# A change to a kernel

A Trainium2 kernel in Tile for eight cores. Each change is traced through the code before it is run; then its result is given, and at the end why.

## The inputs

From the reference program:

~~~python
kernel_name = 'mk_seq_postln_d1_jaxref_r4_c38f5d'
~~~

The reference program's inputs, by name, type and shape, before any split over the cores:

~~~text
L0_attn_q: bfloat16 [8, 1024, 256]
L0_attn_in_proj_weight: bfloat16 [768, 256]
L0_attn_in_proj_bias: bfloat16 [768]
L0_attn_out_w: bfloat16 [256, 256]
L0_attn_out_b: bfloat16 [256]
L0_attn_rel_pe: bfloat16 [129, 16]
L0_ffn_w1: bfloat16 [1024, 256]
L0_ffn_b1: bfloat16 [1024]
L0_ffn_w2: bfloat16 [256, 1024]
L0_ffn_b2: bfloat16 [256]
~~~

## The kernel

This version passes the check below. Lines that stand in the diff are not repeated here, as marked.

~~~python
from concourse import bass, mybir
BF = mybir.dt.bfloat16
F32 = mybir.dt.float32
# ... lines 4 to 12 stand in the diff
    nc = tc.nc
    out = outs[0]
    x_d = ins["L0_attn_q"]
    from contextlib import ExitStack
# ... lines 17 to 55 stand in the diff
                                fill=1.0, base=0, channel_multiplier=1)
        hm = cst.tile([128, 8], F32, name="hm")
        nc.gpsimd.memset(hm[:], 1.0)
        nc.gpsimd.affine_select(out=hm[:], in_=hm[:], pattern=[[-16, 8]], compare_op=ALU.is_ge,
# ... lines 60 to 65 stand in the diff
            nc.gpsimd.affine_select(out=rs[:], in_=rs[:], pattern=[[-16, 2], [0, 8], [-1, 16]],
                                    compare_op=ALU.not_equal, fill=1.0, base=-32 * rg, channel_multiplier=1)
        m8 = cst.tile([128, 32, 8], BF, name="m8")
        nc.gpsimd.memset(m8[:], 1.0)
        nc.gpsimd.affine_select(out=m8[:], in_=m8[:], pattern=[[0, 32], [-16, 8]], compare_op=ALU.is_ge,
                                fill=0.0, base=0, channel_multiplier=1)
        nc.gpsimd.affine_select(out=m8[:], in_=m8[:], pattern=[[0, 32], [16, 8]], compare_op=ALU.is_ge,
                                fill=0.0, base=15, channel_multiplier=-1)
        seld = cst.tile([128, 4, 32], BF, name="seld")
# ... lines 75 to 198 stand in the diff
        al1 = cst.tile([128, 8], F32, name="al1")
        al2 = cst.tile([128, 2], F32, name="al2")
# ... lines 201 to 327 stand in the diff
            for t in range(2):
                nc.vector.bn_stats(out=st[:, t, :], in_=src[:, t, :])
            for t in range(2):
                nc.vector.bn_aggr(out=mv[:, t, :], in_=st[:, t, :])
            ve = wrk.tile([128, 2], F32, tag="ve", name="ve")
            rstd = wrk.tile([128, 2], F32, tag="rstd", name="rstd")
            nc.gpsimd.tensor_scalar(out=ve[:], in0=mv[:, :, 1], scalar1=EPS, scalar2=None, op0=ALU.add)
            nc.gpsimd.tensor_tensor(out=rstd[:], in0=ve[:], in1=halfc[:], op=ALU.pow)
# ... lines 336 to 392 stand in the diff
~~~

## The check

Each version is built for the chip and then run in the instruction-level simulator with its race detector on. The run must end, and the outputs must be finite and agree with the reference within bounds. A version can fail by a data race, a semaphore race, a deadlock, NaN or inf, wrong values, a read of memory that it has not written, or a refusal by the build. The simulator fills memory that was never written with NaN and refuses most reads of bytes that still belong to an earlier tile. Tile gives a tile its slot at its first write; tiles of one tag take their slots in the order in which the code first writes them, while other ready work may be reordered; a deadlock over slots is found when the kernel is built. The race detector takes semaphore waits and drains, with what follows from them, as order. Queue order serves between TensorE's matmuls and transposes, except in the row-tile case below; on another engine it does not order a compute instruction's write after an earlier compute instruction's read, whatever the distance. It also counts as data races, when nothing orders them, two engines on one PSUM bank and 32-partition quadrant, reads included; two matmuls from different row tiles of one tiling mode into one bank and quadrant; and two Pool instructions in which different Q7 cores both read or both write the same 16 partitions, the cores being counted from each operand's start partition. A wait on an engine's compute instruction covers its earlier compute instructions. Most reads of SBUF or PSUM bytes last written under another tensor's name are refused, padding included.

## Change 1, to the kernel above

~~~diff
--- before.py
+++ after.py
@@ -4,9 +4,11 @@
 ACT = mybir.ActivationFunctionType
 ALU = mybir.AluOpType
 AX = mybir.AxisListType
+ET = mybir.EngineType
 NCH = 4
 EPS = 1e-5
 SHIFT = 32.0
+LAG = 3
 def input_shard_spec():
     return {"L0_attn_q": (("core_a", "core_b", "hbm"), None, None)}
 def kernel(tc, ins, outs):
@@ -17,39 +19,42 @@
     with ExitStack() as ctx:
         cst = ctx.enter_context(tc.tile_pool(name="cst", bufs=1))
         wrk = ctx.enter_context(tc.tile_pool(name="wrk", bufs=2))
-        ppool = ctx.enter_context(tc.tile_pool(name="pp", bufs=5))
+        ppool = ctx.enter_context(tc.tile_pool(name="pp", bufs=6))
         ps = ctx.enter_context(tc.tile_pool(name="ps", bufs=3, space=bass.MemoryType.PSUM))
         pso = ctx.enter_context(tc.tile_pool(name="pso", bufs=1, space=bass.MemoryType.PSUM))
+        ctx.enter_context(tc.manual_schedule(engines={ET.PE, ET.Activation, ET.DVE, ET.Pool, ET.SP}))
+        def S(dt=F32, shape=(128, 2, 512)):
+            return ps.tile(list(shape), dt, tag="S", name="S")
+        def MI(dt=F32, shape=(128, 512)):
+            return pso.tile(list(shape), dt, tag="MI", name="MI")
         xn_t = cst.tile([128, 8, 256], BF, name="xn_t")
         xr = x_d[:, :, :].rearrange("o (t p) e -> p (o t) e", p=128)
         win = cst.tile([128, 6, 256], BF, name="win")
         wr = ins["L0_attn_in_proj_weight"][:, :].rearrange("(t p) e -> p t e", p=128)
+        bin_d = ins["L0_attn_in_proj_bias"]
+        pe_d = ins["L0_attn_rel_pe"]
+        binq = cst.tile([128, 6], BF, name="binq")
+        pe2 = cst.tile([2, 8, 16], BF, name="pe2")
+        pe_n = cst.tile([128, 16], BF, name="pe_n")
+        bv = cst.tile([128, 256], BF, name="bv")
+        wo_n = cst.tile([128, 2, 256], BF, name="wo_n")
+        w1_n = cst.tile([128, 8, 256], BF, name="w1_n")
+        w2_n = cst.tile([128, 2, 1024], BF, name="w2_n")
+        b1 = cst.tile([128, 8], BF, name="b1")
+        b2 = cst.tile([128, 256], BF, name="b2")
+        wo_p = cst.tile([128, 2, 16, 32], BF, name="wo_p")
+        nc.scalar.dma_start(out=win[:, 0:3:2, :], in_=wr[:, 0:3:2, :])
         nc.sync.dma_start(out=xn_t[:, 0:4, :], in_=xr[:, 0:4, :])
-        nc.scalar.dma_start(out=win[:], in_=wr)
         nc.sync.dma_start(out=xn_t[:, 4:8, :], in_=xr[:, 4:8, :])
-        binq = cst.tile([128, 6], BF, name="binq")
-        bin_d = ins["L0_attn_in_proj_bias"]
         nc.scalar.dma_start(out=binq[:], in_=bin_d[:].rearrange("(t p) -> p t", p=128), allow_slow_non_contiguous=True)
-        pe_d = ins["L0_attn_rel_pe"]
-        edge = cst.tile([128, 2], BF, name="edge")
-        for i, r in enumerate((0, 128)):
-            for h in range(8):
-                nc.gpsimd.dma_start(out=edge[16 * h:16 * h + 16, i:i + 1],
-                                    in_=pe_d[r:r + 1, :].rearrange("o d -> d o"), allow_slow_non_contiguous=True)
-        pe_n = cst.tile([128, 16], BF, name="pe_n")
-        nc.scalar.dma_start(out=pe_n[:], in_=pe_d[0:128, :])
-        bv = cst.tile([128, 256], BF, name="bv")
-        nc.scalar.dma_start(out=bv[:], in_=bin_d[512:768].partition_broadcast(128))
-        wo_n = cst.tile([128, 2, 256], BF, name="wo_n")
-        nc.sync.dma_start(out=wo_n[:], in_=ins["L0_attn_out_w"][:, :].rearrange("(t p) e -> p t e", p=128))
-        w1_n = cst.tile([128, 8, 256], BF, name="w1_n")
-        nc.sync.dma_start(out=w1_n[:], in_=ins["L0_ffn_w1"][:, :].rearrange("(t p) e -> p t e", p=128))
-        w2_n = cst.tile([128, 2, 1024], BF, name="w2_n")
-        nc.sync.dma_start(out=w2_n[:], in_=ins["L0_ffn_w2"][:, :].rearrange("(t p) e -> p t e", p=128))
-        b1 = cst.tile([128, 8], BF, name="b1")
-        nc.sync.dma_start(out=b1[:], in_=ins["L0_ffn_b1"][:].rearrange("(t p) -> p t", p=128), allow_slow_non_contiguous=True)
-        b2 = cst.tile([128, 256], BF, name="b2")
-        nc.sync.dma_start(out=b2[:], in_=ins["L0_ffn_b2"][:].partition_broadcast(128))
+        for i in range(2):
+            nc.scalar.dma_start(out=pe2[i:i + 1, :, :], in_=pe_d[128 * i:128 * i + 1, :].unsqueeze(1).to_broadcast([1, 8, 16]))
+        nc.sync.dma_start(out=pe_n[:], in_=pe_d[0:128, :])
+        nc.sync.dma_start(out=win[:, 4:6, :], in_=wr[:, 4:6, :])
+        nc.sync.dma_start(out=bv[:], in_=bin_d[512:768].partition_broadcast(128))
+        nc.sync.dma_start(out=win[:, 1:4:2, :], in_=wr[:, 1:4:2, :])
+        zt = cst.tile([128, 512], BF, name="zt")
+        nc.vector.memset(zt[:], 0.0)
         ident = cst.tile([128, 128], BF, name="ident")
         nc.gpsimd.memset(ident[:], 0.0)
         nc.gpsimd.affine_select(out=ident[:], in_=ident[:], pattern=[[-1, 128]], compare_op=ALU.not_equal,
@@ -60,6 +65,9 @@
                                 fill=0.0, base=0, channel_multiplier=1)
         nc.gpsimd.affine_select(out=hm[:], in_=hm[:], pattern=[[16, 8]], compare_op=ALU.is_ge,
                                 fill=0.0, base=15, channel_multiplier=-1)
+        vaug = cst.tile([128, 8, 16, 32], BF, name="vaug")
+        nc.vector.memset(vaug[:], 0.0)
+        nc.vector.memset(vaug[:, :, :, 16:17], 1.0)
         rs = cst.tile([128, 2, 8, 16], BF, name="rs")
         nc.gpsimd.memset(rs[:], 0.0)
         for rg in range(4):
@@ -75,124 +83,86 @@
         nc.gpsimd.memset(seld[:], 0.0)
         nc.gpsimd.affine_select(out=seld[:], in_=seld[:], pattern=[[-32, 4], [0, 32]], compare_op=ALU.not_equal,
                                 fill=1.0, base=-16, channel_multiplier=1)
-        vaug = cst.tile([128, 8, 16, 32], BF, name="vaug")
-        nc.gpsimd.memset(vaug[:], 0.0)
-        nc.gpsimd.memset(vaug[:, :, :, 16:17], 1.0)
-        def S(dt=F32, shape=(128, 2, 512)):
-            return ps.tile(list(shape), dt, tag="S", name="S")
-        def MI(dt=F32, shape=(128, 512)):
-            return pso.tile(list(shape), dt, tag="MI", name="MI")
-        def after(a, b):
-            tc.add_manual_dep(a.ins, b.ins.name, mybir.DependencyInfo(mybir.DependencyClass.NoSync, mybir.DependencyReason.DATA),
-                              reason="psum accumulation flags")
-        def chain(mms):
-            for a, b in zip(mms[1:], mms[:-1]):
-                after(a, b)
+        halfc = cst.tile([128, 2], F32, name="halfc")
+        nc.gpsimd.memset(halfc[:], -0.5)
+        nc.gpsimd.memset(wo_p[:], 0.0)
+        nc.sync.dma_start(out=wo_n[:], in_=ins["L0_attn_out_w"][:, :].rearrange("(t p) e -> p t e", p=128))
+        nc.gpsimd.tensor_copy(out=wo_p[:, :, :, 0:16], in_=wo_n[:].rearrange("p t (h d) -> p t h d", d=16))
+        warm = MI()
+        for _ in range(8):
+            nc.tensor.matmul(warm[:], lhsT=zt[:, 0:128], rhs=zt[:], start=True, stop=True)
         winT = cst.tile([128, 2, 768], BF, name="winT")
+        winT4 = winT[:].rearrange("p k (t j) -> p k t j", j=128)
         xT = cst.tile([128, 2, 1024], BF, name="xT")
-        def tr_win(ts):
-            t_ = S(BF, (128, 2048))
-            for n, t in enumerate(ts):
-                for k in range(2):
-                    nc.tensor.transpose(t_[:, (k * len(ts) + n) * 128:(k * len(ts) + n + 1) * 128],
-                                        win[:, t, k * 128:(k + 1) * 128], ident[:])
+        qT = [cst.tile([128, 1024], BF, name=f"qT{h}") for h in range(2)]
+        kT = [[cst.tile([128, 1024], BF, name=f"kT{h}_{v}") for v in range(3)] for h in range(2)]
+        wt = cst.tile([128, 376], BF, name="wt")
+        pepad = cst.tile([16, 392], BF, name="pepad")
+        kb = cst.tile([128, 2, 3], F32, name="kb")
+        qbs, qbds, onorm = {}, {}, {}
+        def tr_win(ts, t_, ev):
             for k in range(2):
                 for n, t in enumerate(ts):
-                    o = (k * len(ts) + n) * 128
-                    nc.scalar.copy(out=winT[:, k, t * 128:(t + 1) * 128], in_=t_[:, o:o + 128])
+                    o = (k * 2 + n) * 128
+                    nc.tensor.transpose(t_[:, o:o + 128], win[:, t, k * 128:(k + 1) * 128], ident[:])
+            d = ts[1] - ts[0]
+            ev(out=winT4[:, :, ts[0]:ts[1] + 1:d, :], in_=t_[:, 0:512].rearrange("p (k n j) -> p k n j", k=2, n=2))
         def tr_x(th):
             t_ = S(BF, (128, 2048))
             for k in range(2):
                 for n in range(4):
                     o = (k * 4 + n) * 128
                     nc.tensor.transpose(t_[:, o:o + 128], xn_t[:, th * 4 + n, k * 128:(k + 1) * 128], ident[:])
+                ev = (nc.vector.tensor_copy, nc.scalar.copy)[k]
+                ev(out=xT[:, k, th * 512:(th + 1) * 512], in_=t_[:, k * 512:(k + 1) * 512])
+        def proj(t, n, dst):
             for k in range(2):
-                nc.vector.tensor_copy(out=xT[:, k, th * 512:(th + 1) * 512], in_=t_[:, k * 512:(k + 1) * 512])
-        tr_win((0, 2))
+                nc.tensor.matmul(dst, lhsT=winT[:, k, t * 128:(t + 1) * 128],
+                                 rhs=xT[:, k, n * 512:(n + 1) * 512], start=(k == 0), stop=(k == 1))
+        def q_evac(h, n, src):
+            nc.vector.tensor_scalar(out=qT[h][:, n * 512:(n + 1) * 512], in0=src,
+                                    scalar1=binq[:, h:h + 1], scalar2=0.25, op0=ALU.add, op1=ALU.mult)
+        def mkqbd(c, h):
+            q_ = wrk.tile([128, 8, 256], BF, tag="qbd", name="qbd", bufs=3)
+            qbds[(c, h)] = q_
+            for g in range(8):
+                nc.vector.tensor_scalar(out=q_[:, g, :], in0=qT[h][:, c * 256:(c + 1) * 256], scalar1=hm[:, g:g + 1],
+                                        scalar2=None, op0=ALU.mult)
+        def mkqb(c, h, rg):
+            if rg == 0:
+                qbs[(c, h)] = wrk.tile([128, 8, 256], BF, tag="qb", name="qb", bufs=3)
+            p_ = MI()
+            for pp in range(2):
+                nc.tensor.matmul(p_[:, pp * 256:(pp + 1) * 256],
+                                 lhsT=rs[32 * rg:32 * rg + 32, pp, :, :].rearrange("p a b -> p (a b)"),
+                                 rhs=qT[h][32 * rg:32 * rg + 32, c * 256:(c + 1) * 256], start=True, stop=True)
+            m8b = m8[:].rearrange("p a b -> p (a b)").unsqueeze(1).to_broadcast([128, 2, 256])
+            nc.vector.tensor_tensor(out=qbs[(c, h)][:, 2 * rg:2 * rg + 2, :], in0=p_[:].rearrange("p (a i) -> p a i", a=2),
+                                    in1=m8b, op=ALU.mult)
+        t_ = S(BF, (128, 2048))
+        tr_win((0, 2), t_, nc.scalar.copy)
         tr_x(0)
         tr_x(1)
-        qT = [cst.tile([128, 1024], BF, name=f"qT{h}") for h in range(2)]
-        kT = [[cst.tile([128, 1024], BF, name=f"kT{h}_{v}") for v in range(3)] for h in range(2)]
-        qbd = [cst.tile([128, 8, 1024], BF, name=f"qbd{h}") for h in range(2)]
-        qbs = {}
-        kb = cst.tile([128, 2, 3], F32, name="kb")
+        e_ = MI()
+        nc.tensor.matmul(e_[:, 0:2], lhsT=pe2[:].rearrange("p h d -> p (h d)"), rhs=ident[0:2, 0:2], start=True, stop=True)
+        edge = cst.tile([128, 2], F32, name="edge")
+        nc.vector.tensor_copy(out=edge[:], in_=e_[:, 0:2])
         for h in range(2):
             nc.vector.tensor_copy(out=kb[:, h, 0:1], in_=binq[:, 2 + h:3 + h])
             for v in range(2):
                 nc.vector.tensor_tensor(out=kb[:, h, 1 + v:2 + v], in0=binq[:, 2 + h:3 + h], in1=edge[:, v:v + 1], op=ALU.add)
-        def proj(t, dst):
-            p_ = S()
-            for n in range(2):
-                for k in range(2):
-                    nc.tensor.matmul(p_[:, n, :], lhsT=winT[:, k, t * 128:(t + 1) * 128],
-                                     rhs=xT[:, k, n * 512:(n + 1) * 512], start=(k == 0), stop=(k == 1))
-            return p_
-        def projq(h):
-            p_ = proj(h, None)
-            nc.vector.tensor_scalar(out=qT[h][:], in0=p_[:].rearrange("p a b -> p (a b)"),
-                                    scalar1=binq[:, h:h + 1], scalar2=0.25, op0=ALU.add, op1=ALU.mult)
-        def projk(h):
-            p_ = proj(2 + h, None)
-            for v in (0, 1, 2):
-                e = nc.scalar if v == 0 else nc.vector
-                if v == 0:
-                    nc.scalar.activation(out=kT[h][v][:], in_=p_[:].rearrange("p a b -> p (a b)"),
-                                         func=ACT.Identity, bias=kb[:, h, v:v + 1], scale=1.0)
-                else:
-                    nc.vector.tensor_scalar(out=kT[h][v][:], in0=p_[:].rearrange("p a b -> p (a b)"),
-                                            scalar1=kb[:, h, v:v + 1], scalar2=None, op0=ALU.add)
-        def mkqbd(h):
-            for g in range(8):
-                nc.vector.tensor_scalar(out=qbd[h][:, g, :], in0=qT[h][:], scalar1=hm[:, g:g + 1], scalar2=None, op0=ALU.mult)
-        def mkqb(c, h):
-            qb = wrk.tile([128, 8, 256], BF, tag="qb", name="qb", bufs=3)
-            qbs[(c, h)] = qb
-            m8b = m8[:].rearrange("p a b -> p (a b)").unsqueeze(1).to_broadcast([128, 2, 256])
-            for t in range(2):
-                p_ = S()
-                for b in range(2):
-                    rg = 2 * t + b
-                    for pp in range(2):
-                        nc.tensor.matmul(p_[:, b, pp * 256:(pp + 1) * 256],
-                                         lhsT=rs[32 * rg:32 * rg + 32, pp, :, :].rearrange("p a b -> p (a b)"),
-                                         rhs=qT[h][32 * rg:32 * rg + 32, c * 256:(c + 1) * 256], start=True, stop=True)
-                for b in range(2):
-                    hh = 2 * (2 * t + b)
-                    nc.vector.tensor_tensor(out=qb[:, hh:hh + 2, :], in0=p_[:, b, :].rearrange("p (a i) -> p a i", a=2),
-                                            in1=m8b, op=ALU.mult)
-        projq(0)
-        projk(0)
-        mkqbd(0)
-        def mkv():
-            for tp in range(4):
-                p_ = S()
-                for b in range(2):
-                    for k in range(2):
-                        nc.tensor.matmul(p_[:, b, 0:256], lhsT=xT[:, k, (2 * tp + b) * 128:(2 * tp + b + 1) * 128],
-                                         rhs=winT[:, k, 512:768], start=(k == 0), stop=(k == 1))
-                for b in range(2):
-                    nc.vector.tensor_tensor(out=vaug[:, 2 * tp + b, :, 0:16],
-                                            in0=p_[:, b, 0:256].rearrange("p (h d) -> p h d", d=16),
-                                            in1=bv[:].rearrange("p (h d) -> p h d", d=16), op=ALU.add)
-        pepad = cst.tile([16, 392], BF, name="pepad")
-        wt = cst.tile([128, 376], BF, name="wt")
-        def mkwt():
-            t_ = MI(BF, (128, 1024))
-            nc.tensor.transpose(t_[0:16, 0:128], pe_n[:], ident[:])
-            nc.vector.tensor_copy(out=pepad[:, 128:256], in_=t_[0:16, 0:128])
-            nc.vector.tensor_copy(out=pepad[:, 0:128], in_=edge[0:16, 0:1].to_broadcast([16, 128]))
-            nc.vector.tensor_copy(out=pepad[:, 256:392], in_=edge[0:16, 1:2].to_broadcast([16, 136]))
-            for r in range(8):
-                nc.sync.dma_start(out=wt[16 * r:16 * r + 16, :], in_=pepad[:, 8 - r:8 - r + 376])
-        mkwt()
-        tr_win((4, 5))
-        mkv()
-        mkqb(0, 0)
-        tr_win((1, 3))
-        projq(1)
-        projk(1)
-        mkqbd(1)
-        mkqb(0, 1)
+        q_ = MI()
+        proj(0, 0, q_[:])
+        q_evac(0, 0, q_[:])
+        k_ = S()
+        for n in range(2):
+            proj(2, n, k_[:, n, :])
+        mkqbd(0, 0)
+        nc.scalar.activation(out=kT[0][2][:, 512:1024], in_=k_[:, 1, :], func=ACT.Identity, bias=kb[:, 0, 2:3], scale=1.0)
+        nc.scalar.activation(out=kT[0][2][:, 0:512], in_=k_[:, 0, :], func=ACT.Identity, bias=kb[:, 0, 2:3], scale=1.0)
+        t_ = S(BF, (128, 2048))
+        tr_win((4, 5), t_, nc.vector.tensor_copy)
+        nc.scalar.activation(out=kT[0][0][:], in_=k_[:].rearrange("p a b -> p (a b)"), func=ACT.Identity, bias=kb[:, 0, 0:1], scale=1.0)
         woT = cst.tile([128, 4, 256], BF, name="woT")
         w1T = cst.tile([128, 2, 1024], BF, name="w1T")
         w2T = cst.tile([128, 8, 256], BF, name="w2T")
@@ -201,127 +171,160 @@
         b1f = cst.tile([128, 8], F32, name="b1f")
         sg1 = cst.tile([128, 8, 256], BF, name="sg1")
         sg2 = cst.tile([128, 2, 1024], BF, name="sg2")
-        wo_p = cst.tile([128, 2, 16, 32], BF, name="wo_p")
-        def mkweights():
+        def mkv(tp):
+            p_ = MI()
+            for b in range(2):
+                for k in range(2):
+                    nc.tensor.matmul(p_[:, b * 256:(b + 1) * 256], lhsT=xT[:, k, (2 * tp + b) * 128:(2 * tp + b + 1) * 128],
+                                     rhs=winT[:, k, 512:768], start=(k == 0), stop=(k == 1))
+            for b in range(2):
+                nc.vector.tensor_tensor(out=vaug[:, 2 * tp + b, :, 0:16],
+                                        in0=p_[:, b * 256:(b + 1) * 256].rearrange("p (h d) -> p h d", d=16),
+                                        in1=bv[:].rearrange("p (h d) -> p h d", d=16), op=ALU.add)
+        def mkwt():
+            t_ = MI(BF, (128, 1024))
+            nc.tensor.transpose(t_[0:16, 0:128], pe_n[:], ident[:])
+            nc.vector.tensor_copy(out=pepad[:, 128:256], in_=t_[0:16, 0:128])
+            nc.vector.tensor_copy(out=pepad[:, 0:128], in_=edge[0:16, 0:1].to_broadcast([16, 128]))
+            nc.vector.tensor_copy(out=pepad[:, 256:392], in_=edge[0:16, 1:2].to_broadcast([16, 136]))
+            for r in range(8):
+                nc.sync.dma_start(out=wt[16 * r:16 * r + 16, :], in_=pepad[:, 8 - r:8 - r + 376])
+            late_loads()
+        def late_loads():
+            nc.sync.dma_start(out=wo_p[:, :, 0, 16:17], in_=ins["L0_attn_out_b"][:].rearrange("(t p o) -> p t o", p=128, o=1),
+                              allow_slow_non_contiguous=True)
+            nc.sync.dma_start(out=w1_n[:], in_=ins["L0_ffn_w1"][:, :].rearrange("(t p) e -> p t e", p=128))
+            nc.sync.dma_start(out=w2_n[:], in_=ins["L0_ffn_w2"][:, :].rearrange("(t p) e -> p t e", p=128))
+            nc.sync.dma_start(out=b1[:], in_=ins["L0_ffn_b1"][:].rearrange("(t p) -> p t", p=128), allow_slow_non_contiguous=True)
+            nc.sync.dma_start(out=b2[:], in_=ins["L0_ffn_b2"][:].partition_broadcast(128))
+        def mktrw(ts):
+            t_ = MI(BF, (128, 1024))
+            tr_win(ts, t_, nc.vector.tensor_copy)
+        def mkq(h, n):
+            q_ = MI()
+            proj(h, n, q_[:])
+            q_evac(h, n, q_[:])
+        def mkk1(n):
+            k_ = MI()
+            proj(3, n, k_[:])
+            sl = slice(n * 512, (n + 1) * 512)
+            nc.vector.tensor_scalar(out=kT[1][0][:, sl], in0=k_[:], scalar1=kb[:, 1, 0:1], scalar2=None, op0=ALU.add)
+            for v in (2, 1):
+                nc.vector.tensor_scalar(out=kT[1][v][:, sl], in0=kT[1][0][:, sl], scalar1=edge[:, v - 1:v], scalar2=None, op0=ALU.add)
+        def mkk0lo():
+            nc.vector.tensor_scalar(out=kT[0][1][:], in0=kT[0][0][:], scalar1=edge[:, 0:1], scalar2=None, op0=ALU.add)
+        def sign_of(dst, src):
+            f = "p a b -> p (a b)"
+            nc.vector.tensor_scalar(out=dst[:].rearrange(f), in0=src[:].rearrange(f), scalar1=3e38, scalar2=1.0, op0=ALU.mult, op1=ALU.min)
+            nc.vector.tensor_scalar(out=dst[:].rearrange(f), in0=dst[:].rearrange(f), scalar1=-1.0, scalar2=None, op0=ALU.max)
+        def prep_al1():
             nc.vector.tensor_reduce(out=al1[:], in_=w1_n[:], axis=AX.X, op=ALU.add, apply_absolute_value=True)
             nc.vector.tensor_scalar(out=al1[:], in0=al1[:], scalar1=1.0 / 256, scalar2=None, op0=ALU.mult)
+            nc.vector.tensor_copy(out=b1f[:], in_=b1[:])
+        def prep_al2():
             nc.vector.tensor_reduce(out=al2[:], in_=w2_n[:], axis=AX.X, op=ALU.add, apply_absolute_value=True)
             nc.vector.tensor_scalar(out=al2[:], in0=al2[:], scalar1=1.0 / 1024, scalar2=None, op0=ALU.mult)
-            nc.vector.tensor_copy(out=b1f[:], in_=b1[:])
-            nc.scalar.activation(out=sg1[:].rearrange("p a b -> p (a b)"), in_=w1_n[:].rearrange("p a b -> p (a b)"), func=ACT.Sign)
-            nc.scalar.activation(out=sg2[:].rearrange("p a b -> p (a b)"), in_=w2_n[:].rearrange("p a b -> p (a b)"), func=ACT.Sign)
+        def scale_sg2():
             for t in range(2):
                 nc.vector.tensor_scalar(out=sg2[:, t, :], in0=sg2[:, t, :], scalar1=al2[:, t:t + 1], scalar2=None, op0=ALU.mult)
-            nc.gpsimd.memset(wo_p[:], 0.0)
-            nc.gpsimd.tensor_copy(out=wo_p[:, :, :, 0:16], in_=wo_n[:].rearrange("p t (h d) -> p t h d", d=16))
-            nc.sync.dma_start(out=wo_p[:, :, 0, 16:17], in_=ins["L0_attn_out_b"][:].rearrange("(t p o) -> p t o", p=128, o=1),
-                              allow_slow_non_contiguous=True)
+        def mkwoT():
             t_ = MI(BF, (128, 1024))
             for q in range(4):
                 for t in range(2):
                     nc.tensor.transpose(t_[:, (q * 2 + t) * 128:(q * 2 + t + 1) * 128],
                                         wo_p[:, t, 4 * q:4 * q + 4, :].rearrange("p a b -> p (a b)"), ident[:])
             nc.vector.tensor_copy(out=woT[:].rearrange("p q e -> p (q e)"), in_=t_[:])
-            for k in range(2):
-                t_ = MI(BF, (128, 1024))
-                for m in range(8):
-                    nc.tensor.transpose(t_[:, m * 128:(m + 1) * 128], sg1[:, m, k * 128:(k + 1) * 128], ident[:])
-                nc.vector.tensor_copy(out=w1T[:, k, :], in_=t_[:])
-            for mh in range(2):
-                t_ = MI(BF, (128, 1024))
-                for m in range(4):
-                    for t in range(2):
-                        nc.tensor.transpose(t_[:, (m * 2 + t) * 128:(m * 2 + t + 1) * 128],
-                                            sg2[:, t, (mh * 4 + m) * 128:(mh * 4 + m + 1) * 128], ident[:])
-                nc.vector.tensor_copy(out=w2T[:, mh * 4:mh * 4 + 4, :].rearrange("p m d -> p (m d)"), in_=t_[:])
-        def sc_far(c, hf, jb, v, w0, w):
-            i0 = c * 256 + w0
-            for t in range(2):
+        def mkw1T(k):
+            t_ = MI(BF, (128, 1024))
+            for m in range(8):
+                nc.tensor.transpose(t_[:, m * 128:(m + 1) * 128], sg1[:, m, k * 128:(k + 1) * 128], ident[:])
+            nc.vector.tensor_copy(out=w1T[:, k, :], in_=t_[:])
+        def mkw2T(mh):
+            t_ = MI(BF, (128, 1024))
+            for m in range(4):
+                for t in range(2):
+                    nc.tensor.transpose(t_[:, (m * 2 + t) * 128:(m * 2 + t + 1) * 128],
+                                        sg2[:, t, (mh * 4 + m) * 128:(mh * 4 + m + 1) * 128], ident[:])
+            nc.vector.tensor_copy(out=w2T[:, mh * 4:mh * 4 + 4, :].rearrange("p m d -> p (m d)"), in_=t_[:])
+        def far_units(c, hf, jb, v, w0, w):
+            def mk(t):
+                def score():
+                    s_ = S()
+                    for b in range(2):
+                        rg = 2 * t + b
+                        nc.tensor.matmul(s_[:, b, 0:2 * w], lhsT=kT[hf][v][32 * rg:32 * rg + 32, jb * 128:(jb + 1) * 128],
+                                         rhs=qbds[(c, hf)][32 * rg:32 * rg + 32, 2 * rg:2 * rg + 2, w0:w0 + w], start=True, stop=True)
+                    p_ = ppool.tile([128, 2, 512], BF, tag="P", name="P")
+                    nc.scalar.activation(out=p_[:, :, 0:2 * w], in_=s_[:, :, 0:2 * w], func=ACT.Exp, bias=-SHIFT)
+                    segs = [(2 * (2 * t + b) + pp, p_[:, b, pp * w:(pp + 1) * w]) for b in range(2) for pp in range(2)]
+                    return [(jb, w0, w, segs)]
+                return score
+            return [mk(0), mk(1)]
+        def near_unit(c, hf, subs):
+            def score():
                 s_ = S()
-                for b in range(2):
-                    rg = 2 * t + b
-                    nc.tensor.matmul(s_[:, b, 0:2 * w], lhsT=kT[hf][v][32 * rg:32 * rg + 32, jb * 128:(jb + 1) * 128],
-                                     rhs=qbd[hf][32 * rg:32 * rg + 32, 2 * rg:2 * rg + 2, i0:i0 + w], start=True, stop=True)
+                n = len(subs)
+                for b, (jb, s, v) in enumerate(subs):
+                    nc.tensor.matmul(s_[:, b, :], lhsT=kT[hf][v][:, jb * 128:(jb + 1) * 128],
+                                     rhs=qbds[(c, hf)][:, :, s * 64:s * 64 + 64], start=True, stop=(v != 0))
+                    if v == 0:
+                        sv = s_[:, b, :].rearrange("p (h i) -> p h i", i=64)
+                        for g in range(8):
+                            o = jb * 128 - (c * 256 + s * 64 + 8 * g) + 184
+                            nc.tensor.matmul(sv[:, :, 8 * g:8 * g + 8], lhsT=wt[:, o:o + 128],
+                                             rhs=qbs[(c, hf)][:, :, s * 64 + 8 * g:s * 64 + 8 * g + 8], start=False, stop=(g == 7))
                 p_ = ppool.tile([128, 2, 512], BF, tag="P", name="P")
-                nc.scalar.activation(out=p_[:, :, 0:2 * w], in_=s_[:, :, 0:2 * w], func=ACT.Exp, bias=-SHIFT)
-                segs = []
-                for b in range(2):
-                    for pp in range(2):
-                        segs.append((2 * (2 * t + b) + pp, p_[:, b, pp * w:(pp + 1) * w]))
-                yield jb, w0, w, segs
-        def sc_near(c, hf, subs):
-            s_ = S()
-            n = len(subs)
-            for b, (jb, s, v) in enumerate(subs):
-                i0 = c * 256 + s * 64
-                nc.tensor.matmul(s_[:, b, :], lhsT=kT[hf][v][:, jb * 128:(jb + 1) * 128],
-                                 rhs=qbd[hf][:, :, i0:i0 + 64], start=True, stop=(v != 0))
-                if v == 0:
-                    sv = s_[:, b, :].rearrange("p (h i) -> p h i", i=64)
-                    for g in range(8):
-                        o = jb * 128 - (i0 + 8 * g) + 184
-                        nc.tensor.matmul(sv[:, :, 8 * g:8 * g + 8], lhsT=wt[:, o:o + 128],
-                                         rhs=qbs[(c, hf)][:, :, s * 64 + 8 * g:s * 64 + 8 * g + 8], start=False, stop=(g == 7))
-            p_ = ppool.tile([128, 2, 512], BF, tag="P", name="P")
-            nc.scalar.activation(out=p_[:, 0:n, :], in_=s_[:, 0:n, :], func=ACT.Exp, bias=-SHIFT)
-            for b, (jb, s, v) in enumerate(subs):
-                yield jb, s * 64, 64, [(h, p_[:, b, h * 64:(h + 1) * 64]) for h in range(8)]
-        def plan(c):
-            near, items = [], []
-            for jb in range(8):
+                nc.scalar.activation(out=p_[:, 0:n, :], in_=s_[:, 0:n, :], func=ACT.Exp, bias=-SHIFT)
+                return [(jb, s * 64, 64, [(h, p_[:, b, h * 64:(h + 1) * 64]) for h in range(8)]) for b, (jb, s, v) in enumerate(subs)]
+            return score
+        def plan(c, hf):
+            near, far = [], []
+            for jb in range(7, -1, -1):
                 if jb == 2 * c - 1:
                     near.append((jb, 0, 0))
-                    items.append(("F", jb, 1, 64, 192))
+                    far += far_units(c, hf, jb, 1, 64, 192)
                 elif jb == 2 * c:
                     near += [(jb, 0, 0), (jb, 1, 0), (jb, 2, 0), (jb, 3, 1)]
                 elif jb == 2 * c + 1:
                     near += [(jb, 0, 2), (jb, 1, 0), (jb, 2, 0), (jb, 3, 0)]
                 elif jb == 2 * c + 2:
                     near.append((jb, 3, 0))
-                    items.append(("F", jb, 2, 0, 192))
+                    far += far_units(c, hf, jb, 2, 0, 192)
                 else:
-                    items.append(("F", jb, 1 if jb < 2 * c else 2, 0, 256))
-            ns = [("N", near[i:i + 2]) for i in range(0, len(near), 2)]
+                    far += far_units(c, hf, jb, 1 if jb < 2 * c else 2, 0, 256)
+            ns = [near_unit(c, hf, near[i:i + 2]) for i in range(0, len(near), 2)]
+            if c == 0:
+                return far[:10] + [u for p in zip(far[10:], ns) for u in p] + ns[len(far) - 10:]
             res = []
-            while items or ns:
-                if items:
-                    res.append(items.pop(0))
-                if ns:
-                    res.append(ns.pop(0))
+            while far or ns:
+                res += far[:2] + ns[:1]
+                far, ns = far[2:], ns[1:]
             return res
-        onorm = {}
-        def attention(c, hf):
-            o_ = pso.tile([128, 2, 256], F32, tag="O", name="O")
-            started = {}
-            pl = plan(c)
-            total = sum(1 for it in pl for _ in range(2 if it[0] == "F" else len(it[1])))
-            cnt = 0
-            for it in pl:
-                gen = sc_far(c, hf, *it[1:]) if it[0] == "F" else sc_near(c, hf, it[1])
-                for jb, w0, w, segs in gen:
-                    cnt += 1
-                    for h, ap in segs:
-                        cg, qd = h % 4, h // 4
-                        mm = nc.tensor.matmul(o_[32 * cg:32 * cg + 32, qd, w0:w0 + w], lhsT=vaug[:, jb, hf * 8 + h, :], rhs=ap,
-                                              start=cg not in started, stop=False, skip_group_check=True)
-                        if cg in started:
-                            after(mm, started[cg])
-                        else:
-                            started[cg] = mm
-            osb = wrk.tile([128, 512], BF, tag="osb", name="osb")
-            nc.vector.tensor_copy(out=osb[:], in_=o_[:].rearrange("p a b -> p (a b)"))
+        class Acc:
+            pass
+        def av(acc, entry):
+            for jb, w0, w, segs in entry:
+                if acc.o is None:
+                    acc.o = pso.tile([128, 2, 256], F32, tag="O", name="O")
+                for h, ap in segs:
+                    cg, qd = h % 4, h // 4
+                    nc.tensor.matmul(acc.o[32 * cg:32 * cg + 32, qd, w0:w0 + w], lhsT=vaug[:, jb, acc.hf * 8 + h, :], rhs=ap,
+                                     start=cg not in acc.started, stop=False, skip_group_check=True)
+                    acc.started.add(cg)
+        def osb_copy(acc):
+            acc.osb = wrk.tile([128, 512], BF, tag="osb", name="osb")
+            nc.vector.tensor_copy(out=acc.osb[:], in_=acc.o[:].rearrange("p a b -> p (a b)"))
+        def normalise(acc):
             d_ = MI()
-            nc.tensor.matmul(d_[:], lhsT=seld[:].rearrange("p a b -> p (a b)"), rhs=osb[:], start=True, stop=True)
+            nc.tensor.matmul(d_[:], lhsT=seld[:].rearrange("p a b -> p (a b)"), rhs=acc.osb[:], start=True, stop=True)
             rec = wrk.tile([128, 512], F32, tag="rec", name="rec")
             nc.vector.reciprocal(out=rec[:], in_=d_[:])
-            on = wrk.tile([128, 2, 256], BF, tag=f"on{hf}", name=f"on{hf}")
-            nc.vector.tensor_tensor(out=on[:].rearrange("p a b -> p (a b)"), in0=osb[:], in1=rec[:], op=ALU.mult)
-            onorm[(c, hf)] = on
+            on = wrk.tile([128, 2, 256], BF, tag=f"on{acc.hf}", name=f"on{acc.hf}")
+            nc.vector.tensor_tensor(out=on[:].rearrange("p a b -> p (a b)"), in0=acc.osb[:], in1=rec[:], op=ALU.mult)
+            onorm[(acc.c, acc.hf)] = on
         hpre = [cst.tile([128, 8, 256], BF, name=f"hpre{c}") for c in range(NCH)]
-        hact = hpre
         xb = [cst.tile([128, 2, 256], F32, name=f"xb{c}") for c in range(NCH)]
-        halfc = cst.tile([128, 2], F32, name="halfc")
-        nc.gpsimd.memset(halfc[:], -0.5)
+        fin = [cst.tile([128, 2, 256], BF, name=f"fin{c}") for c in range(NCH)]
         def layernorm(src, dst):
             st = wrk.tile([128, 2, 6], F32, tag="st", name="st")
             mv = wrk.tile([128, 2, 2], F32, tag="mv", name="mv")
@@ -336,57 +339,148 @@
             for t in range(2):
                 nc.vector.tensor_scalar(out=dst[:, t, :], in0=src[:, t, :], scalar1=mv[:, t, 0:1], scalar2=rstd[:, t:t + 1],
                                         op0=ALU.subtract, op1=ALU.mult)
-        def post(c, last):
+        xns, xnTs = {}, {}
+        def post_y(c):
             y_ = MI()
             yv = y_[:].rearrange("p (t e) -> p t e", t=2)
-            chain([nc.tensor.matmul(yv[:, t, :], lhsT=onorm[(c, q // 2)][:, q % 2, t * 128:(t + 1) * 128], rhs=woT[:, q, :],
-                                    start=(q == 0), stop=(q == 3)) for t in range(2) for q in range(4)])
+            for t in range(2):
+                for q in range(4):
+                    nc.tensor.matmul(yv[:, t, :], lhsT=onorm[(c, q // 2)][:, q % 2, t * 128:(t + 1) * 128], rhs=woT[:, q, :],
+                                     start=(q == 0), stop=(q == 3))
             r_ = wrk.tile([128, 2, 256], F32, tag="r", name="r")
             nc.vector.tensor_tensor(out=r_[:], in0=yv, in1=xn_t[:, 2 * c:2 * c + 2, :], op=ALU.add)
             xn = wrk.tile([128, 2, 256], BF, tag="xn", name="xn")
             layernorm(r_, xn)
             for t in range(2):
                 nc.gpsimd.tensor_tensor(out=xb[c][:, t, :], in0=xn[:, t, :], in1=b2[:], op=ALU.add)
+            xns[c] = xn
+        def post_t(c):
             t_ = MI(BF, (128, 1024))
             for k in range(2):
                 for t in range(2):
                     o = (k * 2 + t) * 128
-                    nc.tensor.transpose(t_[:, o:o + 128], xn[:, t, k * 128:(k + 1) * 128], ident[:])
+                    nc.tensor.transpose(t_[:, o:o + 128], xns[c][:, t, k * 128:(k + 1) * 128], ident[:])
             xnT = wrk.tile([128, 2, 256], BF, tag="xnT", name="xnT")
             nc.vector.tensor_copy(out=xnT[:].rearrange("p a b -> p (a b)"), in_=t_[:, 0:512])
-            for mp in range(4):
-                f_ = S(F32, (128, 512)) if last else MI()
-                chain([nc.tensor.matmul(f_[:, u * 256:(u + 1) * 256], lhsT=w1T[:, k, (2 * mp + u) * 128:(2 * mp + u + 1) * 128],
-                                        rhs=xnT[:, k, :], start=(k == 0), stop=(k == 1)) for u in range(2) for k in range(2)])
-                for u in range(2):
-                    m = 2 * mp + u
-                    nc.vector.tensor_scalar(out=hpre[c][:, m, :], in0=f_[:, u * 256:(u + 1) * 256], scalar1=al1[:, m:m + 1],
-                                            scalar2=b1f[:, m:m + 1], op0=ALU.mult, op1=ALU.add)
-        for c in range(NCH):
-            for hf in range(2):
-                attention(c, hf)
-                if c + 1 < NCH:
-                    mkqb(c + 1, hf)
-                if c == 0 and hf == 0:
-                    mkweights()
-            post(c, c == NCH - 1)
-        fin = [cst.tile([128, 2, 256], BF, name=f"fin{c}") for c in range(NCH)]
-        every = [cst.tile([128, 8, 512], BF, name=f"every{c}") for c in range(NCH)]
-        with tc.collective(replica_groups=[list(range(8))], shared_outs=[e[:] for e in every], sems=NCH) as cc:
-            for c in range(NCH):
-                nc.scalar.activation(out=hact[c][:].rearrange("p a b -> p (a b)"), in_=hpre[c][:].rearrange("p a b -> p (a b)"),
-                                     func=ACT.Gelu)
-                y_ = S(F32, (128, 2, 256))
-                chain([nc.tensor.matmul(y_[:, t, :], lhsT=hact[c][:, m, t * 128:(t + 1) * 128], rhs=w2T[:, m, :],
-                                        start=(m == 0), stop=(m == 7)) for t in range(2) for m in range(8)])
-                r_ = wrk.tile([128, 2, 256], F32, tag="r", name="r")
-                nc.vector.tensor_tensor(out=r_[:], in0=y_[:], in1=xb[c][:], op=ALU.add)
-                layernorm(r_, fin[c])
-                cc.remote_dma_broadcast_einops(every[c][:], fin[c][:].rearrange("p a b -> p (a b)"), remote_sem=cc.sems[c], repeat="R p f -> S p R f")
-            for c in range(NCH):
-                cc.wait_inc(cc.sems[c], 16, acquire=[every[c][:]])
-                for t in range(2):
-                    eng = nc.sync if t == 0 else nc.scalar
-                    tok = c * 256 + t * 128
-                    eng.dma_start(out=out[:, tok:tok + 128, :].rearrange("r p e -> p r e"),
+            xnTs[c] = xnT
+        def ffn1(c, m, dst):
+            for k in range(2):
+                nc.tensor.matmul(dst, lhsT=w1T[:, k, m * 128:(m + 1) * 128], rhs=xnTs[c][:, k, :], start=(k == 0), stop=(k == 1))
+        def post_f(c, mp):
+            f_ = MI()
+            for u in range(2):
+                ffn1(c, 2 * mp + u, f_[:, u * 256:(u + 1) * 256])
+            for u in range(2):
+                m = 2 * mp + u
+                nc.vector.tensor_scalar(out=hpre[c][:, m, :], in0=f_[:, u * 256:(u + 1) * 256], scalar1=al1[:, m:m + 1],
+                                        scalar2=b1f[:, m:m + 1], op0=ALU.mult, op1=ALU.add)
+        def gelu(c):
+            nc.scalar.activation(out=hpre[c][:].rearrange("p a b -> p (a b)"), in_=hpre[c][:].rearrange("p a b -> p (a b)"), func=ACT.Gelu)
+        ysave = {}
+        def ffn2(c, t):
+            if t == 0:
+                ysave[c] = MI() if c < 2 else S(F32, (128, 512))
+            yv = ysave[c][:].rearrange("p (t e) -> p t e", t=2)
+            for m in range(8):
+                nc.tensor.matmul(yv[:, t, :], lhsT=hpre[c][:, m, t * 128:(t + 1) * 128], rhs=w2T[:, m, :], start=(m == 0), stop=(m == 7))
+        def ln2(c):
+            yv = ysave[c][:].rearrange("p (t e) -> p t e", t=2)
+            r_ = wrk.tile([128, 2, 256], F32, tag="r", name="r")
+            nc.vector.tensor_tensor(out=r_[:], in0=yv, in1=xb[c][:], op=ALU.add)
+            layernorm(r_, fin[c])
+        every = [cst.tile([128, 8, 512], BF, name=f"every{c % 2}_{c}") if c < 2 else None for c in range(NCH)]
+        every[2], every[3] = (cst.tile([128, 8, 512], BF, name=f"every{c}") for c in (2, 3))
+        cc = ctx.enter_context(tc.collective(replica_groups=[list(range(8))], shared_outs=[e[:] for e in every], sems=NCH))
+        def send(c):
+            cc.remote_dma_broadcast_einops(every[c][:], fin[c][:].rearrange("p a b -> p (a b)"), remote_sem=cc.sems[c], repeat="R p f -> S p R f")
+        def store(c):
+            cc.wait_inc(cc.sems[c], 16, acquire=[every[c][:]])
+            for t in range(2):
+                tok = c * 256 + t * 128
+                nc.sync.dma_start(out=out[:, tok:tok + 128, :].rearrange("r p e -> p r e"),
                                   in_=every[c][:].rearrange("p r (t e) -> p r t e", t=2)[:, :, t, :])
+        blocks = [(c, hf) for c in range(NCH) for hf in range(2)]
+        tasks = {}
+        def at(b, s, *fs):
+            tasks.setdefault((b, s), []).extend(fs)
+        def L(f, *a):
+            return lambda: f(*a)
+        at(0, 0, L(mkv, 3)); at(0, 1, mkwt); at(0, 2, L(mktrw, (1, 3)), mkk0lo); at(0, 3, L(mkv, 2))
+        at(0, 4, L(mkqb, 0, 0, 0)); at(0, 5, L(mkk1, 0)); at(0, 6, L(mkv, 1)); at(0, 7, L(mkqb, 0, 0, 1))
+        at(0, 8, L(mkqb, 0, 0, 2)); at(0, 9, L(mkqb, 0, 0, 3)); at(0, 10, L(mkv, 0)); at(0, 11, L(mkk1, 1))
+        at(0, 12, L(mkq, 1, 0), L(mkqbd, 0, 1)); at(0, 13, L(mkq, 0, 1)); at(0, 14, L(mkq, 1, 1))
+        for rg, s in enumerate((3, 5, 6, 7)):
+            at(1, s, L(mkqb, 0, 1, rg))
+        at(1, 8, mkwoT); at(1, 9, prep_al1); at(1, 11, L(sign_of, sg1, w1_n))
+        for rg, s in enumerate((12, 13, 14, 15)):
+            at(1, s, L(mkqb, 1, 0, rg))
+        at(1, 10, L(mkqbd, 1, 0))
+        at(2, 7, L(mkw1T, 0)); at(2, 8, L(mkw1T, 1))
+        at(3, 11, prep_al2); at(3, 13, L(sign_of, sg2, w2_n)); at(3, 15, scale_sg2)
+        at(4, 2, L(mkw2T, 0)); at(4, 3, L(mkw2T, 1))
+        for b, (c, hf) in enumerate(blocks):
+            if 2 <= b and b + 1 < len(blocks):
+                c2, h2 = blocks[b + 1]
+                sl = (3, 5, 9, 11) if hf == 0 else (5, 6, 7, 8)
+                if b == 4:
+                    sl = (5, 7, 9, 11)
+                for rg, s in enumerate(sl):
+                    at(b, s, L(mkqb, c2, h2, rg))
+                at(b, 9, L(mkqbd, c2, h2))
+            if hf == 0 and c > 0:
+                at(b, 6, L(post_y, c - 1)); at(b, 10, L(post_t, c - 1))
+                for mp in range(4):
+                    at(b, 12 + mp, L(post_f, c - 1, mp))
+        at(5, 1, L(gelu, 0), L(gelu, 1))
+        at(5, 9, L(ffn2, 0, 0)); at(5, 10, L(ffn2, 0, 1), L(ln2, 0), L(send, 0))
+        at(5, 12, L(ffn2, 1, 0)); at(5, 13, L(ffn2, 1, 1), L(ln2, 1), L(send, 1))
+        at(7, 5, L(store, 0)); at(7, 9, L(store, 1))
+        stream = []
+        for b, (c, hf) in enumerate(blocks):
+            acc = Acc()
+            acc.c, acc.hf, acc.o, acc.started = c, hf, None, set()
+            us = plan(c, hf)
+            for j, u in enumerate(us):
+                stream.append((b, j, u, acc, j == len(us) - 1))
+            assert len(us) == 17, len(us)
+        pend = []
+        ready = []
+        for b, j, u, acc, last in stream:
+            entry = u()
+            for f in ready:
+                f()
+            ready = []
+            if (b, j) in tasks and not (b > 0 and False):
+                for f in tasks.pop((b, j)):
+                    f()
+            if b > 0 and j == 4:
+                normalise(prev)
+            pend.append((entry, acc, last))
+            if len(pend) > LAG:
+                e, a, l = pend.pop(0)
+                av(a, e)
+                if l:
+                    osb_copy(a)
+                    prev = a
+        assert not tasks, tasks
+        for e, a, l in pend:
+            av(a, e)
+        gelu(2)
+        osb_copy(a)
+        normalise(a)
+        post_y(3)
+        ffn2(2, 0)
+        ffn2(2, 1)
+        post_t(3)
+        f2 = [S(F32, (128, 4, 256)) for _ in range(2)]
+        for m in range(8):
+            ffn1(3, m, f2[m // 4][:, m % 4, :])
+            nc.scalar.activation(out=hpre[3][:, m, :], in_=f2[m // 4][:, m % 4, :], func=ACT.Gelu, bias=b1f[:, m:m + 1], scale=al1[:, m:m + 1])
+        ln2(2)
+        send(2)
+        ffn2(3, 0)
+        ffn2(3, 1)
+        ln2(3)
+        send(3)
+        store(2)
+        store(3)
~~~

### Trace

1. The diff by hunk.
- Header: `ET`, `LAG = 3`.
- Setup: `pp` goes to 6 buffers. `manual_schedule` covers PE, ACT, DVE, Pool and SP. Loads are split and reordered, `pe2` and `zt` are new, and `wo_p` moves to the front.
- Constants: `vaug` is now cleared by VectorE.
- Prologue: `warm`; `edge` is F32 from a matmul; `qbd` becomes a 3-buffer `wrk` tile per block; `mkqb` handles one row group per `MI`.
- Weights: split into tasks, with `sign_of` in place of `ACT.Sign`.
- Attention: scoring units, with the value matmuls `LAG` units behind.
- Tail: post, ffn and collective split into tasks; sends and stores interleaved.

2. PSUM space. Tag `S` holds at most 4 KiB (F32 2x512, BF 2048, F32 4x256), so 3 buffers take 6 banks. `MI` takes one bank and `O` one. That is 8 of 8, and no tile grows past its slot. SBUF shrinks: two `qbd` of 16 KiB become three of 4 KiB, while `P` adds one 2 KiB buffer.

3. Does the prologue write everything it reads?
- `winT` for t=0,2 comes from `win[:, 0:3:2, :]`. `tr_win` puts (k,n) at `(k * 2 + n) * 128`, and the evacuation views 0:512 as `(k n j)` into `winT4[:, :, 0:3:2, :]`. These match.
- (4,5) uses step 1 and (1,3) uses `1:4:2`, each with its own load.
- The edge matmul has K=2: output[16h+d, i] = `pe2[i,h,d]`, rows 0 and 128 of `pe_d`. That equals the removed sixteen small DMAs, and only columns 0:2 are read.
- F32 `edge` is a legal per-partition scalar and tensor operand.

4. In `tr_x`, k=0 goes to VectorE and k=1 to ScalarE. 1024 bf16 are 2 KiB, so both halves sit in one bank and PE writes the second while VectorE reads the first. Is this a bank collision? The Trainium skill's PSUM page says such pairs do collide, reads included. Tile serialises a same-bank pair of two engines within a tensor, and the manual order only fixes queue order. Both transposes and copies name the one `t_`, so they are ordered.

5. `warm` is never read, and `e_` takes the same `MI` slot. Eight K=128 matmuls precede a K=2 one. Both are TensorE in queue order, and the full-height tile is not another row tile of the same tiling mode. `mkqb` for rg=0..3 uses different row tiles in one bank, but each `p_` is read by the VectorE multiply before the slot goes to the next. Far units place b=0,1 in separate banks, and reuse comes after the Exp.

6. Does the fixed order deadlock on a slot? A cycle needs an old tile accessed, in code order, by or after the instruction that first writes the tile that takes its slot.
- Prologue `S`: `t_`, two `tr_x`, `k_`, `t_`. `k_` is read once more after the fifth tile, with only two live.
- `ysave[0]` is an `MI` from (5,9) to (5,10). Block 5 uses `MI` at 4 (normalise), 5..8 (`mkqb`), 9, 10, 12, 13. `mkqbd` at 9 uses none, so nothing lands between. `ysave[1]` spans 12 to 13, likewise alone.
- Tail `S`: `ysave[2]`, `f2[0]`, `f2[1]` fill three slots. `ysave[3]` is first written after `ln2(2)`, which frees the first. No cycle.
- `P`: at most 4 live of 6. `qb`, `qbd`: two live blocks of 3.

7. The stream by hand. Step j traces unit j, then tasks, then the value matmul of unit j-3.
- Plan lengths. c=0: far 12, near 9 giving 5 units, 10+4+3 = 17. c=1: far 12, near 10, 5 units, 17. c=3: far 12, near 9, 17. The assert holds.
- Block 0: near units start at index 11. `mkqb(0,0,·)` runs at 4, 7, 8, 9, and `mkwt` at 1. `kT[0][2]` exists before the loop; `kT[0][1]` at step 2 is first used by the last near unit, 16.
- Values: jb=7 is consumed at step 3 with `mkv(3)` at 0; jb=5 at 7 with `mkv(2)` at 3; jb=3 at 11 with `mkv(1)` at 6; jb=1 first at 14 with `mkv(0)` at 10.
- Block 1: `kT[1]` halves arrive at (0,5) and (0,11), after `mktrw((1, 3))` at 2. `mkqbd(0,1)` runs at (0,12) after `mkq(1,0)`. Its `qb` at 3, 5, 6, 7 precedes near unit 11.
- Block 2: `qb` at (1,12)..(1,15), first near unit at 2. Columns from 512 come from `mkq` at (0,13) and (0,14), before c=2.

8. Is `prev` set before `normalise(prev)`? Unit 16 of block b-1 pops at (b,2), where `osb_copy` runs and `prev` is set; step 4 follows. `post_y(c-1)` at (2c,6) finds both `onorm` entries. The next block's `O` is first written at (b,3), after that copy. At the end, three pending entries leave `a` as block 7.

9. Accumulation bits. The `after` edges are gone. The PSUM page says `first_mm` clears the whole bank for the written quadrant, so the first matmul of each `cg` must lead. `start=cg not in acc.started` follows trace order, and PE is under the manual schedule. Later columns find clear bits and overwrite, then accumulate. In `f2` two groups share a bank, but each k=0,1 pair closes before the next start.

10. Weights. `sg1` at (1,11) precedes `mkw1T` at (2,7); `sg2` at (3,13) and its scale at (3,15) precede (4,2). `al1` at (1,9) precedes (2,12). `wo_p`: memset, copy into 0:16, then the bias DMA at 16:17, all before `mkwoT` at (1,8).

11. Does `sign_of` reach inf? w·3e38 leaves the range only above |w| of about 1.13; the min and max bring the rest to ±1, and 0 stays 0. The distribution is not printed; such large projection weights are unlikely. The second rounding of `kT[1][v]` is bf16-sized.

12. Tail Gelu applies `scale=al1`, `bias=b1f`, the same affine `post_f` writes to `hpre`. All operands are legal pointer scalars.

13. Collective. Each `every[c]` is its own tile, and each semaphore has one wait for 16. `store(0)` at (7,5) follows `send(0)` at (5,10) on every core, so no core waits for a send queued behind its own wait. `acquire` orders the SP reads. The builder's treatment of a collective under a manual order is not printed.

14. Weighing. No fault was found. The riskiest new access is the `MI` bank carrying `ysave[0]` across two steps, closed by `at(5, 10, L(ffn2, 0, 1), L(ln2, 0), L(send, 0))` with no `MI` between. What remains is large weights in `sign_of` and the unseen collective handling. The forecast is a pass.

Verdict before the run: it passes the check (chance of passing: 80 in 100).

### Result

The version passed the check.

## Why change 1 passed

A near version deadlocked:

~~~text
concourse.bass_interp.DeadlockException: Deadlock detected!
Tile MI_3145 (needed by I-3146, InstMatmult from kernel.py::362) is waiting for a slot of tag 'MI' (without tag= or offset=, a tile's tag is its name) of pool 'pso' (bufs=1); all of that tag's slots are held by MI_3128.
If the tiles on a line above must be live at the same time, raise bufs= for their tag or give some of them another tag.
Core 0, ins I-3147, InstMatmult from kernel.py::362 deadlocked waiting for instruction I-3146, InstMatmult from kernel.py::362 to start in instruction I-3147
[cut]
~~~

From that version to this one:

~~~diff
--- before.py
+++ after.py
@@ -380,5 +380,5 @@
         def ffn2(c, t):
             if t == 0:
-                ysave[c] = MI()
+                ysave[c] = MI() if c < 2 else S(F32, (128, 512))
             yv = ysave[c][:].rearrange("p (t e) -> p t e", t=2)
             for m in range(8):
~~~

The easiest place to break is the tail. There `ffn2(2, 0)` and `ffn2(2, 1)` fill `ysave[2]`, `post_t(3)` follows, and `ysave[2]` is read only later, by `ln2(2)`. `post_t` takes `t_ = MI(BF, (128, 1024))`, and tag `MI` has one slot (`pso`, `bufs=1`).

In the near version `ysave[c] = MI()` put `ysave[2]` in that slot. The message says `MI_3145` waits while `MI_3128` holds every slot. Between the two ids lie 3129 to 3144, sixteen numbers, which fits the 2×8 matmuls of `ffn2(2, ·)`. Counted from the header of the last hunk, line 362 is the transpose in `post_t`, and only `post_t(3)` comes while a `ysave` tile still waits for its `ln2`. So `MI_3128` is `ysave[2]` and `MI_3145` the `t_` of `post_t(3)`; I-3147 would be the next transpose.

The slot is freed only after `ln2(2)`. That add stands on VectorE behind `post_t`'s copy of `t_`, under `manual_schedule`, and the copy needs the transposes. This closes the cycle.

`MI() if c < 2 else S(F32, (128, 512))` breaks it. `ysave[2]`, `f2[0]` and `f2[1]` take the three `S` slots, and `ysave[3]` comes after `ln2(2)`. For c < 2 no other `MI` tile falls between `ffn2(c, 0)` and `ln2`.

The deciding rule, that a tile gets its slot at first write and same-tag tiles are first written in code order, comes from the check's text; the message shows its effect.

On a chip. No chip run of this version is shown, and a pass in the simulator leaves that open.

The trace in hindsight. The forecast was right. Step 6 decided it: it states the cycle condition, and its tail count (`ysave[2]`, `f2[0]`, `f2[1]`, then `ysave[3]` after `ln2(2)`) holds on recount. It did not say that `post_t(3)` writes an `MI` tile while `ysave[2]` is live, which is why the `S` arm is needed. Step 14 named `ysave[0]` instead, a safe but less exposed place.

Step 11 guessed at the weight range, which is not printed; step 13 left the collective under a manual order open. The pass shows that neither did harm in this run; it does not give the weight range. `cc.wait_inc` only declares that the semaphore will gain the count and by default holds no engine, so here a send could not be stuck behind it; the later accesses of `every[c]` wait.

To carry over. When a PSUM accumulator of a one-slot tag is kept across several separately scheduled steps under a manual order, list every tile of that tag first written between its first write and its last read, straight-line tail code included.
